# A change to a kernel

A Trainium2 kernel in raw Bass. Each change is traced through the code before it is run; then its result is given, and at the end why.

## The reference

~~~python
import numpy as np
import jax
import jax.numpy as jnp
def _softmax(x, axis=-1):
    return jax.nn.softmax(x, axis=axis)
def _gelu(x):
    return jax.nn.gelu(x, approximate=True)
def _silu(x):
    return jax.nn.silu(x)
def _sigmoid(x):
    return jax.nn.sigmoid(x)
def _layernorm(x, axis=-1, eps=1e-05):
    m = jnp.mean(x, axis=axis, keepdims=True)
    v = jnp.var(x, axis=axis, keepdims=True)
    return (x - m) / jnp.sqrt(v + eps)
def _scatter_add(tgt, idx, src, axis=0):
    return tgt.at[idx].add(src)
def _segment_sum(src, seg, n):
    return jax.ops.segment_sum(src, seg, n)
kernel_name = 'mk_rec_standalone_d1_rec_r8_4c93f6'
def setup_inputs(seed: int=0):
    np.random.seed(seed)
    _w = jnp.asarray
    def _rec_inputs():
        import jax
        import jax.numpy as jnp
        _rk = jax.random.key(seed)
        r_x = jax.random.bernoulli(jax.random.fold_in(_rk, 1), 0.0009984, (1024, 10202)).astype(jnp.float32)
        return r_x
    r_x = _rec_inputs()
    def _L0_rec_setup():
        import jax, jax.numpy as jnp
        import numpy as np
        VOCAB = 10202
        DIM = 32
        BATCH = 512
        key = jax.random.key(seed)
        k1, k2 = jax.random.split(key)
        x = (jax.random.uniform(k1, (BATCH, VOCAB), dtype=jnp.float32) < 0.001).astype(jnp.float32)
        w = jax.random.normal(k2, (VOCAB, DIM), dtype=jnp.float32) * 0.05
        b = jnp.zeros((DIM,), dtype=jnp.float32)
        return {'x': x, 'w': w, 'b': b}
    _L0_rec_all = _L0_rec_setup()
    _L0_rec_in = {k: v for k, v in _L0_rec_all.items() if k in ('w', 'b')}
    del _L0_rec_all
    return {'r_x': r_x, 'L0_rec_w': _L0_rec_in['w'], 'L0_rec_b': _L0_rec_in['b']}
def reference(r_x, L0_rec_w, L0_rec_b):
    import jax
    import jax.numpy as jnp
    def _L0_rec_ref(x, w, b):
        import jax, jax.numpy as jnp
        import numpy as np
        VOCAB = 10202
        DIM = 32
        BATCH = 512
        h = jax.nn.sigmoid(x @ w + b)
        y_pred = jax.nn.sigmoid(h @ w.T)
        return y_pred
    y = _L0_rec_ref(r_x, L0_rec_w, L0_rec_b)
    return y
_drawn_inputs = setup_inputs
def setup_inputs(seed=0):
    import zlib
    import numpy as np
    out = dict(_drawn_inputs(seed))
    spreads = {'L0_rec_b': (0.0, 2.0)}
    factors = {'r_x': 8.0}
    for name, (base, spread) in spreads.items():
        noise = np.random.default_rng([zlib.crc32(name.encode()), seed]).standard_normal(out[name].shape)
        drawn = base * np.exp(spread * noise) if base else spread * noise
        out[name] = jnp.asarray(drawn.astype(out[name].dtype))
    for name, factor in factors.items():
        out[name] = (out[name] * factor).astype(out[name].dtype)
    return out
~~~

## The kernel

This version passes the check below.

~~~python
import concourse.bass as bass
from concourse import mybir
from contextlib import ExitStack
def rec_autoencoder(nc: bass.Bass, x: bass.AP, w: bass.AP, b: bass.AP, y: bass.AP):
    f32 = mybir.dt.float32
    bf16 = mybir.dt.bfloat16
    ALU = mybir.AluOpType
    ACT = mybir.ActivationFunctionType
    ROWS, V = x.shape
    D = w.shape[1]
    P = 128
    GROUPS = P // D
    TILES = ROWS // P
    BLOCKS = -(-V // P)
    LAST = V - (BLOCKS - 1) * P
    ROUND = 4
    ROUNDS = BLOCKS // ROUND
    CHUNK_ROUNDS = 4
    CHUNK = CHUNK_ROUNDS * ROUND * P
    CHUNKS = ROUNDS // CHUNK_ROUNDS
    BANK = 512
    PAIR = 2 * BANK
    PAIRS = -(-V // PAIR)
    STACKED = 3
    BEHIND = 3
    LAG = 2
    TURNED = 4
    FILL = 8
    FILLS = BLOCKS // FILL
    assert V > (PAIRS - 1) * PAIR and BLOCKS % (ROUND * CHUNK_ROUNDS) == 0 and ROUNDS == 2 * PAIRS
    x_tiles = x.rearrange("(t p) v -> t p v", p=P)
    y_tiles = y.rearrange("(t p) v -> t p v", p=P)
    def chunk_cols(c):
        return slice(c * CHUNK, min(V, (c + 1) * CHUNK))
    def pair_cols(k):
        return slice(k * PAIR, min(V, (k + 1) * PAIR))
    ctx = ExitStack()
    with ctx:
        def sb(name, shape, dt=f32):
            return ctx.enter_context(nc.sbuf_tensor(name, shape, dt))
        def pb(name, shape):
            return ctx.enter_context(nc.psum_tensor(name, shape, f32))
        def sem(name):
            return ctx.enter_context(nc.semaphore(name))
        x_sb = sb("x_sb", [P, 2 * CHUNKS, CHUNK])
        y_sb = sb("y_sb", [P, PAIRS, PAIR])
        w_sb = sb("w_sb", [P, BLOCKS, D])
        stack_a = sb("stack_a", [P, BLOCKS * P], bf16)
        stack_b = sb("stack_b", [P, BLOCKS * P], bf16)
        turned = sb("turned", [P, TURNED, ROUND * P])
        quarters = sb("quarters", [P, P])
        h_sb = sb("h_sb", [P, 2, P])
        h_rest = sb("h_rest", [P, P])
        h_mid = sb("h_mid", [P, P], bf16)
        h_a = sb("h_a", [P, 2, P], bf16)
        h_b = sb("h_b", [P, 2, P], bf16)
        bias = sb("bias", [P, 1])
        warm = sb("warm", [1, 1])
        ident = sb("ident", [P, P])
        ident_bf = sb("ident_bf", [P, P], bf16)
        same_d = sb("same_d", [P, P])
        parts = y_sb[:, :, :].rearrange("p a b -> p (a b)").bitcast(bf16)
        part_a = parts[:, 0:BLOCKS * P].rearrange("p (c g d) -> p c g d", g=GROUPS, d=D)
        part_b = parts[:, BLOCKS * P:2 * BLOCKS * P].rearrange("p (c g d) -> p c g d", g=GROUPS, d=D)
        w_rest = stack_b[:, 0:2 * BLOCKS * D].bitcast(f32).rearrange("p (c d) -> p c d", d=D)
        turn_ps = [pb(f"turn_ps{i}", [P, BANK]) for i in range(2)]
        sum_ps = [pb(f"sum_ps{i}", [P, BANK]) for i in range(2)]
        logit_ps = [pb(f"logit_ps{i}", [P, PAIR]) for i in range(2)]
        w_loaded = sem("w_loaded")
        w_padded = sem("w_padded")
        bias_loaded = sem("bias_loaded")
        x_loaded = [sem(f"x_loaded{i}") for i in range(2 * CHUNKS)]
        consts_ready = sem("consts_ready")
        pool_step = sem("pool_step")
        part1_ready = sem("part1_ready")
        rest_ready = sem("rest_ready")
        part2_ready = sem("part2_ready")
        part3_ready = sem("part3_ready")
        part_act = sem("part_act")
        w_turned = sem("w_turned")
        w_stacked_dve = sem("w_stacked_dve")
        w_stacked_act = sem("w_stacked_act")
        round_turned = sem("round_turned")
        round_copied = sem("round_copied")
        round_summed = sem("round_summed")
        quarters_copied = sem("quarters_copied")
        sum_ready = sem("sum_ready")
        h_ready = sem("h_ready")
        h_split = sem("h_split")
        logits_ready = sem("logits_ready")
        probs_ready = sem("probs_ready")
        stored = [sem(f"stored{i}") for i in range(PAIRS)]
        def fill_bank(f):
            return logit_ps[f // 2 % 2][:, :].bitcast(bf16)[:, f % 2 * FILL * P:(f % 2 + 1) * FILL * P]
        def fill_stack(f):
            stack = stack_a if f < FILLS else stack_b
            return stack[:, f % FILLS * FILL * P:(f % FILLS + 1) * FILL * P]
        def fills_after(t, r):
            at = PAIRS * t + r // 2 - BEHIND
            return [2 * at, 2 * at + 1] if r % 2 and 0 <= at < FILLS else []
        block = ctx.enter_context(nc.Block())
        @block.sync
        def _(sp):
            def load(t, parity, c):
                cols = chunk_cols(c)
                slot = parity * CHUNKS + c
                sp.dma_start(x_sb[:, slot, 0:cols.stop - cols.start],
                             x_tiles[t, :, cols]).then_inc(x_loaded[slot], 16)
            def store(t, k):
                cols = pair_cols(k)
                sp.wait_ge(probs_ready, PAIRS * t + k + 1)
                sp.dma_start(y_tiles[t, :, cols],
                             y_sb[:, k, 0:cols.stop - cols.start]).then_inc(stored[k], 16)
            def tile_step(t, parity, loads, stores, late_stores):
                for r in range(ROUNDS):
                    if loads and r % CHUNK_ROUNDS == CHUNK_ROUNDS - 1:
                        sp.wait_ge(round_turned, ROUNDS * t + r + 1)
                        load(t + 2, parity, r // CHUNK_ROUNDS)
                    if r % 2:
                        k = r // 2
                        if k < BEHIND and late_stores:
                            store(t - 2, PAIRS - BEHIND + k)
                        if k >= BEHIND and stores:
                            store(t - 1, k - BEHIND)
            sp.wait_ge(w_padded, 1)
            sp.dma_start(w_sb[:, 0:BLOCKS - 1, :],
                         w[0:(BLOCKS - 1) * P, :].rearrange("(c p) d -> p c d", p=P)).then_inc(w_loaded, 16)
            sp.dma_start(w_sb[0:LAST, BLOCKS - 1, :], w[(BLOCKS - 1) * P:V, :]).then_inc(w_loaded, 16)
            for c in range(CHUNKS):
                load(0, 0, c)
            for g in range(GROUPS):
                sp.dma_start(bias[g * D:(g + 1) * D, 0:1], b.rearrange("(d o) -> d o", o=1)).then_inc(bias_loaded, 16)
            for c in range(CHUNKS):
                load(1, 1, c)
            tile_step(0, 0, True, False, False)
            tile_step(1, 1, True, True, False)
            with sp.Fori(0, (TILES - 4) // 2) as i:
                for e in range(2):
                    tile_step(2 * i + 2 + e, e, True, True, True)
            for t in range(TILES - 2, TILES):
                tile_step(t, t % 2, False, True, True)
            for k in range(BEHIND):
                store(TILES - 2, PAIRS - BEHIND + k)
            for k in range(PAIRS):
                store(TILES - 1, k)
            for k in range(PAIRS):
                sp.wait_ge(stored[k], 16 * TILES)
        @block.gpsimd
        def _(pool):
            steps = [0]
            def step(ins):
                steps[0] += 1
                ins.then_inc(pool_step, 1)
                pool.wait_ge(pool_step, steps[0])
            nc.gpsimd.memset(w_sb[:, BLOCKS - 1, :], 0.0).then_inc(w_padded, 1)
            step(nc.gpsimd.memset(ident[:, :], 0.0))
            step(nc.gpsimd.affine_select(out=ident[:, :], in_=ident[:, :], compare_op=ALU.not_equal, fill=1.0,
                                         base=0, pattern=[[-1, P]], channel_multiplier=1))
            nc.gpsimd.tensor_copy(ident_bf[:, :], ident[:, :])
            step(nc.gpsimd.memset(same_d[:, :], 0.0))
            for g in range(GROUPS):
                v = same_d[:, :].rearrange("p (g d) -> p g d", d=D)
                ins = nc.gpsimd.affine_select(out=v, in_=v, compare_op=ALU.not_equal, fill=1.0,
                                              base=-g * D, pattern=[[0, GROUPS], [-1, D]], channel_multiplier=1)
                if g < GROUPS - 1:
                    step(ins)
            ins.then_inc(consts_ready, 1)
            pool.wait_ge(part2_ready, 1)
            nc.gpsimd.tensor_tensor(part_b[:, :, 0, :], w_rest, part_a[:, :, 1, :], ALU.subtract).then_inc(part3_ready, 1)
            def split_h(t, parity, n, reuse):
                c = [0]
                def then(ins):
                    c[0] += 1
                    ins.then_inc(pool_step, 1)
                    pool.wait_ge(pool_step, n + c[0])
                a, bb, h = h_a[:, parity, :], h_b[:, parity, :], h_sb[:, parity, :]
                pool.wait_ge(h_ready, t + 1)
                if reuse:
                    pool.wait_ge(logits_ready, PAIRS * (t - 1))
                then(nc.gpsimd.tensor_copy(a, h))
                then(nc.gpsimd.tensor_tensor(h_rest[:, :], h, a, ALU.subtract))
                then(nc.gpsimd.tensor_copy(h_mid[:, :], h_rest[:, :]))
                then(nc.gpsimd.tensor_tensor(bb, h_rest[:, :], h_mid[:, :], ALU.subtract))
                nc.gpsimd.tensor_copy(bb[0:D], a[0:D]).then_inc(h_split, 1)
                nc.gpsimd.tensor_copy(bb[2 * D:3 * D], h_mid[2 * D:3 * D, :]).then_inc(h_split, 1)
                nc.gpsimd.tensor_copy(a[2 * D:4 * D], h_mid[2 * D:4 * D, :]).then_inc(h_split, 1)
            STEPS = 4
            base = steps[0]
            for t in range(TILES):
                split_h(t, t % 2, base + STEPS * t, t >= 2)
        @block.scalar
        def _(act):
            def decode(t, k, first):
                cols = pair_cols(k)
                n = cols.stop - cols.start
                act.wait_ge(logits_ready, PAIRS * t + k + 1)
                if not first:
                    act.wait_ge(stored[k], 16 * t)
                nc.scalar.activation(y_sb[:, k, 0:n], logit_ps[k % 2][:, 0:n],
                                     ACT.Sigmoid).then_inc(probs_ready, 1)
            def encode(t, parity, reuse):
                act.wait_ge(sum_ready, t + 1)
                if reuse:
                    act.wait_ge(h_split, STACKED * (t - 1))
                nc.scalar.activation(h_sb[:, parity, :], sum_ps[parity][:, 0:P], ACT.Sigmoid,
                                     bias=bias[:, 0:1]).then_inc(h_ready, 1)
            def fill(f):
                act.wait_ge(w_turned, f + 1)
                nc.scalar.copy(fill_stack(f), fill_bank(f)).then_inc(w_stacked_act, 1)
            def tile_step(t, parity, decodes, late_decodes):
                for k in range(PAIRS):
                    if k == 1:
                        encode(t - 1, parity, late_decodes)
                    if k < BEHIND and late_decodes:
                        decode(t - 2, PAIRS - BEHIND + k, False)
                    if k >= BEHIND and decodes:
                        decode(t - 1, k - BEHIND, not late_decodes)
            act.wait_ge(consts_ready, 1)
            nc.scalar.activation(warm[0:1, 0:1], ident[0:1, 0:1], ACT.Sigmoid)
            act.wait_ge(w_loaded, 32)
            nc.scalar.copy(part_a[:, :, 2, :], w_sb[:, :, :]).then_inc(part_act, 1)
            nc.scalar.copy(part_b[:, :, 1, :], w_sb[:, :, :]).then_inc(part_act, 1)
            act.wait_ge(rest_ready, 1)
            nc.scalar.copy(part_a[:, :, 3, :], w_rest).then_inc(part_act, 1)
            nc.scalar.copy(part_b[:, :, 3, :], w_rest).then_inc(part_act, 1)
            act.wait_ge(part3_ready, 1)
            nc.scalar.copy(part_b[:, :, 2, :], part_b[:, :, 0, :]).then_inc(part_act, 1)
            for f in range(1, 2 * FILLS, 2):
                fill(f)
            act.wait_ge(bias_loaded, 16 * GROUPS)
            for k in range(PAIRS):
                if k == 1:
                    encode(0, 0, False)
                if k >= BEHIND:
                    decode(0, k - BEHIND, True)
            for k in range(PAIRS):
                if k == 1:
                    encode(1, 1, False)
                if k < BEHIND:
                    decode(0, PAIRS - BEHIND + k, True)
                else:
                    decode(1, k - BEHIND, False)
            with act.Fori(0, (TILES - 4) // 2) as i:
                for e in range(2):
                    tile_step(2 * i + 3 + e, e, True, True)
            for t in (TILES - 1,):
                tile_step(t, (t - 1) % 2, True, True)
            decode(TILES - 2, PAIRS - BEHIND, False)
            encode(TILES - 1, (TILES - 1) % 2, True)
            for k in range(PAIRS - BEHIND + 1, PAIRS):
                decode(TILES - 2, k, False)
            for k in range(PAIRS):
                decode(TILES - 1, k, False)
        @block.vector
        def _(dve):
            def copy_round(t, r, first):
                slot = r % TURNED
                dve.wait_ge(round_turned, ROUNDS * t + r + 1)
                if not (first and r < TURNED):
                    dve.wait_ge(round_summed, ROUNDS * t + r + 1 - TURNED)
                if r < ROUNDS - 1:
                    nc.vector.tensor_copy(turned[:, slot, :], turn_ps[r % 2][:, :]).then_inc(round_copied, 1)
                else:
                    full = (ROUND - 1) * P
                    nc.vector.tensor_copy(turned[:, slot, 0:full], turn_ps[r % 2][:, 0:full])
                    nc.vector.tensor_copy(turned[0:LAST, slot, full:], turn_ps[r % 2][0:LAST, full:]).then_inc(round_copied, 1)
            def copy_quarters(t, parity, first):
                dve.wait_ge(round_summed, ROUNDS * (t + 1))
                if not first:
                    dve.wait_ge(sum_ready, t)
                nc.vector.tensor_copy(quarters[:, :], sum_ps[parity][:, 0:P]).then_inc(quarters_copied, 1)
            def tile_step(t, parity, first):
                for r in range(ROUNDS):
                    copy_round(t, r, False)
                    if r == LAG - 1:
                        copy_quarters(t - 1, 1 - parity, first)
            def fill(f):
                dve.wait_ge(w_turned, f + 1)
                nc.vector.tensor_copy(fill_stack(f), fill_bank(f)).then_inc(w_stacked_dve, 1)
            dve.wait_ge(w_loaded, 32)
            nc.vector.tensor_copy(part_a[:, :, 0, :], w_sb[:, :, :]).then_inc(part1_ready, 1)
            dve.wait_ge(part1_ready, 1)
            nc.vector.tensor_tensor(w_rest, w_sb[:, :, :], part_a[:, :, 0, :], ALU.subtract).then_inc(rest_ready, 1)
            for r in range(ROUNDS):
                copy_round(0, r, True)
                if r == 1:
                    dve.wait_ge(rest_ready, 1)
                    nc.vector.tensor_copy(part_a[:, :, 1, :], w_rest).then_inc(part2_ready, 1)
                for f in fills_after(0, r)[0:1]:
                    fill(f)
            for r in range(ROUNDS):
                copy_round(1, r, False)
                if r == LAG - 1:
                    copy_quarters(0, 0, True)
                for f in fills_after(1, r)[0:1]:
                    fill(f)
            with dve.Fori(0, (TILES - 2) // 2) as i:
                for e in range(2):
                    tile_step(2 * i + 2 + e, e, False)
            copy_quarters(TILES - 1, (TILES - 1) % 2, False)
        @block.tensor
        def _(pe):
            def turn(t, parity, r):
                bank = turn_ps[r % 2]
                slot = parity * CHUNKS + r // CHUNK_ROUNDS
                for j in range(ROUND):
                    at = (r % CHUNK_ROUNDS * ROUND + j) * P
                    n = P if (r, j) != (ROUNDS - 1, ROUND - 1) else LAST
                    ins = nc.tensor.transpose(bank[0:n, j * P:(j + 1) * P], x_sb[:, slot, at:at + n], ident[:, :])
                ins.then_inc(round_turned, 1)
            def add_round(parity, r):
                for j in range(ROUND):
                    n = P if (r, j) != (ROUNDS - 1, ROUND - 1) else LAST
                    ins = nc.tensor.matmul(sum_ps[parity][j * D:(j + 1) * D, 0:P], w_sb[0:n, ROUND * r + j, :],
                                           turned[0:n, r % TURNED, j * P:(j + 1) * P],
                                           start=(r == 0), stop=(r == ROUNDS - 1))
                ins.then_inc(round_summed, 1)
            def add_quarters(t, parity):
                pe.wait_ge(quarters_copied, t + 1)
                nc.tensor.matmul(sum_ps[parity][:, 0:P], same_d[:, :], quarters[:, :],
                                 start=True, stop=True).then_inc(sum_ready, 1)
            def decode(t, parity, k, free):
                if k == 0:
                    pe.wait_ge(h_split, STACKED * (t + 1))
                if free:
                    pe.wait_ge(probs_ready, PAIRS * t + k - 1)
                cols = pair_cols(k)
                for at in range(cols.start, cols.stop, BANK):
                    n = min(BANK, cols.stop - at)
                    out = logit_ps[k % 2][:, at - cols.start:at - cols.start + n]
                    nc.tensor.matmul(out, h_a[:, parity, :], stack_a[:, at:at + n], start=True, stop=False)
                    ins = nc.tensor.matmul(out, h_b[:, parity, :], stack_b[:, at:at + n], start=False, stop=True)
                ins.then_inc(logits_ready, 1)
            def fill(f):
                if f == 0:
                    pe.wait_ge(part_act, 3)
                    pe.wait_ge(part2_ready, 1)
                if f == FILLS:
                    pe.wait_ge(part_act, 5)
                    pe.wait_ge(part3_ready, 1)
                if f >= 4:
                    pe.wait_ge(w_stacked_act if f % 2 else w_stacked_dve, f // 2 - 1)
                part = part_a if f < FILLS else part_b
                for j in range(FILL):
                    lhs = part[:, f % FILLS * FILL + j, :, :].rearrange("p g d -> p (g d)")
                    ins = nc.tensor.transpose(fill_bank(f)[:, j * P:(j + 1) * P], lhs, ident_bf[:, :])
                ins.then_inc(w_turned, 1)
            def round_step(t, parity, use, r, started, reuse):
                if r % CHUNK_ROUNDS == 0:
                    pe.wait_ge(x_loaded[parity * CHUNKS + r // CHUNK_ROUNDS], 16 * use)
                if started or r >= LAG:
                    pe.wait_ge(round_copied, ROUNDS * t + r + 1 - LAG)
                turn(t, parity, r)
                if r >= LAG:
                    if r == LAG and reuse:
                        pe.wait_ge(h_ready, t - 1)
                    add_round(parity, r - LAG)
                elif started:
                    add_round(1 - parity, ROUNDS - LAG + r)
                if r == LAG + 1 and started:
                    add_quarters(t - 1, 1 - parity)
            pe.wait_ge(consts_ready, 1)
            for r in range(ROUNDS):
                if r == LAG:
                    pe.wait_ge(w_loaded, 32)
                round_step(0, 0, 1, r, False, False)
                for f in fills_after(0, r):
                    fill(f)
            for r in range(ROUNDS):
                round_step(1, 1, 1, r, True, False)
                for f in fills_after(1, r):
                    fill(f)
                if r % 2 and r // 2 >= BEHIND:
                    if r // 2 == BEHIND:
                        pe.wait_ge(w_stacked_dve, FILLS)
                        pe.wait_ge(w_stacked_act, FILLS)
                    decode(0, 0, r // 2 - BEHIND, r // 2 - BEHIND >= 2)
            with pe.Fori(0, (TILES - 2) // 2) as i:
                for e in range(2):
                    t = 2 * i + 2 + e
                    for r in range(ROUNDS):
                        round_step(t, e, i + 2, r, True, True)
                        if r % 2 and r // 2 < BEHIND:
                            decode(t - 2, e, PAIRS - BEHIND + r // 2, True)
                        if r % 2 and r // 2 >= BEHIND:
                            decode(t - 1, 1 - e, r // 2 - BEHIND, True)
            last = (TILES - 1) % 2
            pe.wait_ge(round_copied, ROUNDS * TILES)
            for r in range(ROUNDS - LAG, ROUNDS):
                add_round(last, r)
            decode(TILES - 2, 1 - last, PAIRS - BEHIND, True)
            add_quarters(TILES - 1, last)
            for k in range(PAIRS - BEHIND + 1, PAIRS):
                decode(TILES - 2, 1 - last, k, True)
            for k in range(PAIRS):
                decode(TILES - 1, last, k, True)
_INS = ['r_x', 'L0_rec_w', 'L0_rec_b']
def kernel(**inputs):
    import numpy as _np
    import concourse.bacc as _bacc
    from concourse import mybir as _mybir
    from concourse.bass_utils import run_bass_kernel_spmd as _run
    nc = _bacc.Bacc("TRN2", target_bir_lowering=False, num_devices=1)
    arrays, args = {}, []
    for name in _INS:
        a = _np.ascontiguousarray(inputs[name])
        arrays[f"in_{name}_dram"] = a
        args.append(nc.dram_tensor(f"in_{name}_dram", a.shape, _mybir.dt.from_np(a.dtype), kind="ExternalInput").ap())
    shape = inputs['r_x'].shape
    args.append(nc.dram_tensor("out_0_dram", shape, _mybir.dt.float32, kind="ExternalOutput").ap())
    rec_autoencoder(nc, *args)
    r = _run(nc, [arrays], core_ids=[0])
    return r.results[0]["out_0_dram"]
~~~

## The check

Each version is built for the chip and then run in the instruction-level simulator with its race detector on. The run must end, and the outputs must be finite and agree with the reference within bounds. A version can fail by a data race, a semaphore race, a deadlock, NaN or inf, wrong values, a read of memory that it has not written, or a refusal by the build. The simulator fills memory that was never written with NaN and refuses most reads of bytes that still belong to an earlier tile.

## Change 1, to the kernel above

~~~diff
--- before.py
+++ after.py
@@ -43,7 +43,7 @@
         def sem(name):
             return ctx.enter_context(nc.semaphore(name))
         x_sb = sb("x_sb", [P, 2 * CHUNKS, CHUNK])
-        y_sb = sb("y_sb", [P, PAIRS, PAIR])
+        y_sb = sb("y_sb", [P, CHUNKS, CHUNK])
         w_sb = sb("w_sb", [P, BLOCKS, D])
         stack_a = sb("stack_a", [P, BLOCKS * P], bf16)
         stack_b = sb("stack_b", [P, BLOCKS * P], bf16)
@@ -89,7 +89,7 @@
         h_split = sem("h_split")
         logits_ready = sem("logits_ready")
         probs_ready = sem("probs_ready")
-        stored = [sem(f"stored{i}") for i in range(PAIRS)]
+        stored = [sem(f"stored{i}") for i in range(CHUNKS)]
         def fill_bank(f):
             return logit_ps[f // 2 % 2][:, :].bitcast(bf16)[:, f % 2 * FILL * P:(f % 2 + 1) * FILL * P]
         def fill_stack(f):
@@ -107,10 +107,11 @@
                 sp.dma_start(x_sb[:, slot, 0:cols.stop - cols.start],
                              x_tiles[t, :, cols]).then_inc(x_loaded[slot], 16)
             def store(t, k):
-                cols = pair_cols(k)
-                sp.wait_ge(probs_ready, PAIRS * t + k + 1)
-                sp.dma_start(y_tiles[t, :, cols],
-                             y_sb[:, k, 0:cols.stop - cols.start]).then_inc(stored[k], 16)
+                if k % 2:
+                    cols = chunk_cols(k // 2)
+                    sp.wait_ge(probs_ready, PAIRS * t + k + 1)
+                    sp.dma_start(y_tiles[t, :, cols],
+                                 y_sb[:, k // 2, 0:cols.stop - cols.start]).then_inc(stored[k // 2], 16)
             def tile_step(t, parity, loads, stores, late_stores):
                 for r in range(ROUNDS):
                     if loads and r % CHUNK_ROUNDS == CHUNK_ROUNDS - 1:
@@ -122,16 +123,9 @@
                             store(t - 2, PAIRS - BEHIND + k)
                         if k >= BEHIND and stores:
                             store(t - 1, k - BEHIND)
-            sp.wait_ge(w_padded, 1)
-            sp.dma_start(w_sb[:, 0:BLOCKS - 1, :],
-                         w[0:(BLOCKS - 1) * P, :].rearrange("(c p) d -> p c d", p=P)).then_inc(w_loaded, 16)
-            sp.dma_start(w_sb[0:LAST, BLOCKS - 1, :], w[(BLOCKS - 1) * P:V, :]).then_inc(w_loaded, 16)
-            for c in range(CHUNKS):
-                load(0, 0, c)
-            for g in range(GROUPS):
-                sp.dma_start(bias[g * D:(g + 1) * D, 0:1], b.rearrange("(d o) -> d o", o=1)).then_inc(bias_loaded, 16)
-            for c in range(CHUNKS):
-                load(1, 1, c)
+            for t in range(2):
+                for c in range(CHUNKS):
+                    load(t, t, c)
             tile_step(0, 0, True, False, False)
             tile_step(1, 1, True, True, False)
             with sp.Fori(0, (TILES - 4) // 2) as i:
@@ -143,8 +137,8 @@
                 store(TILES - 2, PAIRS - BEHIND + k)
             for k in range(PAIRS):
                 store(TILES - 1, k)
-            for k in range(PAIRS):
-                sp.wait_ge(stored[k], 16 * TILES)
+            for c in range(CHUNKS):
+                sp.wait_ge(stored[c], 16 * TILES)
         @block.gpsimd
         def _(pool):
             steps = [0]
@@ -194,9 +188,10 @@
                 cols = pair_cols(k)
                 n = cols.stop - cols.start
                 act.wait_ge(logits_ready, PAIRS * t + k + 1)
-                if not first:
-                    act.wait_ge(stored[k], 16 * t)
-                nc.scalar.activation(y_sb[:, k, 0:n], logit_ps[k % 2][:, 0:n],
+                if not first and k % 2 == 0:
+                    act.wait_ge(stored[k // 2], 16 * t)
+                at = k % 2 * PAIR
+                nc.scalar.activation(y_sb[:, k // 2, at:at + n], logit_ps[k % 2][:, 0:n],
                                      ACT.Sigmoid).then_inc(probs_ready, 1)
             def encode(t, parity, reuse):
                 act.wait_ge(sum_ready, t + 1)
@@ -215,6 +210,12 @@
                         decode(t - 2, PAIRS - BEHIND + k, False)
                     if k >= BEHIND and decodes:
                         decode(t - 1, k - BEHIND, not late_decodes)
+            act.dma_start(w_sb[:, 0:BLOCKS - 1, :],
+                          w[0:(BLOCKS - 1) * P, :].rearrange("(c p) d -> p c d", p=P)).then_inc(w_loaded, 16)
+            act.wait_ge(w_padded, 1)
+            act.dma_start(w_sb[0:LAST, BLOCKS - 1, :], w[(BLOCKS - 1) * P:V, :]).then_inc(w_loaded, 16)
+            for g in range(GROUPS):
+                act.dma_start(bias[g * D:(g + 1) * D, 0:1], b.rearrange("(d o) -> d o", o=1)).then_inc(bias_loaded, 16)
             act.wait_ge(consts_ready, 1)
             nc.scalar.activation(warm[0:1, 0:1], ident[0:1, 0:1], ACT.Sigmoid)
             act.wait_ge(w_loaded, 32)
@@ -277,13 +278,15 @@
             def fill(f):
                 dve.wait_ge(w_turned, f + 1)
                 nc.vector.tensor_copy(fill_stack(f), fill_bank(f)).then_inc(w_stacked_dve, 1)
-            dve.wait_ge(w_loaded, 32)
-            nc.vector.tensor_copy(part_a[:, :, 0, :], w_sb[:, :, :]).then_inc(part1_ready, 1)
-            dve.wait_ge(part1_ready, 1)
-            nc.vector.tensor_tensor(w_rest, w_sb[:, :, :], part_a[:, :, 0, :], ALU.subtract).then_inc(rest_ready, 1)
             for r in range(ROUNDS):
                 copy_round(0, r, True)
-                if r == 1:
+                if r == LAG - 1:
+                    dve.wait_ge(w_loaded, 32)
+                    nc.vector.tensor_copy(part_a[:, :, 0, :], w_sb[:, :, :]).then_inc(part1_ready, 1)
+                    dve.wait_ge(part1_ready, 1)
+                    nc.vector.tensor_tensor(w_rest, w_sb[:, :, :], part_a[:, :, 0, :],
+                                            ALU.subtract).then_inc(rest_ready, 1)
+                if r == 2 * LAG - 1:
                     dve.wait_ge(rest_ready, 1)
                     nc.vector.tensor_copy(part_a[:, :, 1, :], w_rest).then_inc(part2_ready, 1)
                 for f in fills_after(0, r)[0:1]:
~~~

### Trace

1. The diff, hunk by hunk.
 - `y_sb` goes from `[P, PAIRS, PAIR]` to `[P, CHUNKS, CHUNK]`; `parts`, `part_a` and `part_b` alias it.
 - `stored` shrinks from PAIRS to CHUNKS semaphores.
 - `store` acts only for odd k and writes one chunk from slot `k // 2`.
 - SP loses the `w_padded` wait and the `w` and `bias` loads; the two x load loops become one nest.
 - SP's closing waits run over CHUNKS.
 - ACT `decode` waits on `stored[k // 2]` for even k only and writes at offset `k % 2 * PAIR`.
 - ACT gains the two `w` DMAs, a `w_padded` wait between them, and the four bias DMAs.
 - DVE's first split of `w_sb` moves after round 1, and the `part_a[:, :, 1, :]` copy moves from r == 1 to r == 3.

2. Constants. V = 10202 gives BLOCKS = 80, LAST = 10202 - 79*128 = 90, ROUNDS = 20, CHUNK = 4*4*128 = 2048, CHUNKS = 5, PAIRS = 10, TILES = 8, FILLS = 10. `y_sb` was 10*1024 = 10240 words per partition and is now 5*2048 = 10240. As bf16 that is 20480 elements, exactly the 2*80*128 used by `part_a` and `part_b`. The flattening in `parts` stays contiguous, so the space is unchanged.

3. Indices of the new output layout. For k = 0, `decode` writes `y_sb[:, 0, 0:1024]`; k = 1 writes `y_sb[:, 0, 1024:2048]`. For k = 8, slot 4 gets 0:1024. For k = 9, columns 9216:10202 give n = 986, written at 1024:2010. `store(t, 9)` takes `chunk_cols(4)` = 8192:10202, width 2010, and reads `y_sb[:, 4, 0:2010]`. Every byte read was written by those two activations, and the columns match.

4. Does the store see both halves? It waits `probs_ready >= 10t + k + 1` with k odd. `probs_ready` is raised only by ACT decodes, in the order of k, and the Trainium skill's PSUM page says ScalarE's queue is strict FIFO, with engine-attached updates firing at completion. For t = 0, k = 1 the wait is 2, so decodes 0 and 1 have both counted. The even half is covered by the count itself.

5. Is the second half overwritten while the previous tile's store still reads it? Odd k has no wait of its own. In `decode(t, 0)`, `act.wait_ge(stored[0], 16 * t)` is met when the stores of tiles 0..t-1 for chunk 0 have finished; `decode(t, 1)` follows on the same sequencer. The split slots were checked: `decode(t, 6)` is issued with the on-time group, and `decode(t, 7)` is the first late one, so chunk 3's even wait precedes it. For 8 and 9 both are late, in order. Every first-use tile is t = 0 with `first` True; tile 1 passes False and waits 16. The overwrite is ordered.

6. Can two increments on one `stored[c]` be confused? `store(t, k)` needs probs of tile t, which ACT produced only after `stored[c] >= 16t`. So at most one DMA per semaphore is in flight, and 16t means exactly t full stores. The last wait is 16*8 = 128, with one store per chunk per tile: odd k = 1, 3, 5 in the on-time group, 7 and 9 in the late one. In SP's tail, `store(6, 7)` and `store(6, 9)` act, `store(6, 8)` does nothing, and then tile 7 gives five.

7. Does postponing a store make a cycle? `decode(t, 0)` on ACT needs `store(t-1, 1)`, issued by SP in tile_step(t) at r = 9, after load waits of at most `round_turned` 20t + 8. PE emits `decode(t, 0)` in its step t+1, after those rounds. Worst case: `decode(t, 8)` needs `store(t-1, 9)`, issued in SP's tile_step(t+1) at r = 5, after the load wait for 20(t+1) + 4. ACT reaches that decode beside PE's step t+2, r = 3. PE's round 3 of step t+1 depends only on earlier decodes. Tail: `decode(7, 8)` needs `store(6, 9)`, issued before the tile 7 stores. Nothing circles.

8. The `w` loads on ACT. The skill's DMA page lists DMAs issued from ACT as HWDGE, a legal issuer for a plain copy. The first covers blocks 0..78, disjoint from Pool's memset of block 79, so it needs no `w_padded`. The second writes `w_sb[0:90, 79, :]` after `act.wait_ge(w_padded, 1)`; Pool's memset is its first instruction and waits on nothing. All readers wait `w_loaded >= 32`, reachable only when both DMAs have all 16 increments, and that also carries the memset of rows 90..127. The partial-count warning on shared semaphores concerns intermediate values; 32 is the full total. `bias_loaded` is likewise awaited at 64 before `encode(0, ...)`.

9. Does the removed SP `w_padded` wait guard x? The x loads touch only `x_sb`, whose first use has no earlier owner. The nest issues `load(0, 0, c)` then `load(1, 1, c)`, with the same slots 0..4 and 5..9.

10. DVE's new order. Rounds 0 and 1 copy `turn_ps` into slots 0 and 1, needing only PE's transposes, which wait on `x_loaded` and `consts_ready`. At r = 1 DVE waits `w_loaded`, writes `part_a[..0..]`, waits `part1_ready`, and writes `w_rest`; at r = 3 it writes `part_a[..1..]` behind `rest_ready`. The operands of the subtract both start at partition 0. PE at r = 2 waits `w_loaded` and `round_copied >= 1`, which DVE gave before its own wait. DVE round 2 needs `round_turned >= 3`, given by PE's r = 2; round 3 needs 4, for which PE needs `round_copied >= 2`. All are available.

11. Does the later split reach the fills? `fills_after(0, r)` first fires at r = 7. PE's fill 0 waits `part_act >= 3` and `part2_ready >= 1`. DVE gives part2 after round 3, which asks nothing of r = 7; ACT's third copy needs `rest_ready` from DVE's r = 1. Fill 10, at r = 17 (at = 5), waits `part_act` 5 and `part3_ready`, from Pool after `part2_ready`. `w_rest` lies in `stack_b`, first overwritten by fill 10's copy after `w_turned >= 11`, so its readers (ACT, DVE, Pool) are behind those waits.

12. Are the aliased `part_*` bytes dead before the first `y_sb` write? `decode(0, 0)` on PE waits both `w_stacked` counts at 10, so all 20 fills were transposed and copied; `logits_ready` then frees ACT. With chunk slots, k = 0 covers the same first 1024 words as before.

13. Weighing: no step left an open access. The riskiest is the odd-half write of `y_sb` without its own wait, closed by `act.wait_ge(stored[k // 2], 16 * t)` at the preceding even k on the same queue. The forecast is that the version passes.

Verdict before the run: it passes the check (chance of passing: 93 in 100).

### Result

The version passed the check.

## Why change 1 passed

A near version failed with a data race:

~~~text
RaceCondition: Single-core race (core 0)
READ(stack_b) without proper synchronization with prior op WRITE(stack_b) which is DVE instruction #4, but this READ is only synchronized with DVE instructions through #3.
Prior Instruction I-732 : DVE TensorTensor wait:S[part1_ready]>=1 out=[dt.float32@stack_b_set:[[5120, 128], [1, 2560]]] in=[dt.float32@w_sb_set:[[2560, 128], [1, 2560]], dt.bfloat16@y_sb_set:[[20480, 128], [128, 80], [1, 32]]] op=AluOpType.subtract  update:S[rest_ready]++1
Current Instruction I-737 : DVE TensorCopy out=[dt.bfloat16@y_sb_set+32:[[20480, 128], [128, 80], [1, 32]]] in=[dt.float32@stack_b_set:[[5120, 128], [1, 2560]]]  update:S[part2_ready]++1
~~~

From that version to this one:

~~~diff
--- before.py
+++ after.py
@@ -288,4 +288,5 @@
                                             ALU.subtract).then_inc(rest_ready, 1)
                 if r == 2 * LAG - 1:
+                    dve.wait_ge(rest_ready, 1)
                     nc.vector.tensor_copy(part_a[:, :, 1, :], w_rest).then_inc(part2_ready, 1)
                 for f in fills_after(0, r)[0:1]:
~~~

The place most easily broken is DVE's copy of `w_rest` into `part_a[:, :, 1, :]`, which the change moves to `r == 2 * LAG - 1` while the subtract that writes `w_rest` moves to `r == LAG - 1`. It holds because `dve.wait_ge(rest_ready, 1)` still stands directly before the copy, and the subtract's own `then_inc(rest_ready, 1)` meets it.

The near version lacks only that wait. Its message names the pair: I-732, the subtract writing `stack_b` (home of `w_rest`), and I-737, the copy reading it. In DVE order the subtract is #4, after two round copies and the first split. DVE was synchronized only through #3, which is what `dve.wait_ge(part1_ready, 1)` proves. The `round_turned` waits of rounds 2 and 3 do not help: PE gets there on `round_copied` 1 and 2, both from before the subtract.

The deciding rule comes from the message: DVE program order does not order a read after a write. The Trainium skill's VectorE page agrees that a same-engine read-after-write is unsafe, but reports that one intervening DVE op removed the measured staleness. Two round copies intervene here, so harm on a chip is doubtful; not run.

The chunk-wide stores hold through the even-k `stored` wait and the odd-k `probs_ready` count.

The trace in hindsight. The forecast was right. Step 10 decided the place the near run broke: it put the write of `part_a[..1..]` "behind `rest_ready`". Steps 3 to 7 closed the paired stores, and step 8 the loads moved to ACT. Recounted: 2010 columns in the last chunk, 128 for each final `stored` wait, 64 for `bias_loaded`, fill 10 at r = 17. The pass settles, for the simulator only, the doubts about the unwaited odd halves, the deferred stores and the later split.

To carry over. When a producer and its consumer on VectorE are moved apart in a loop, check that a wait or an explicit drain before the consumer still covers the producer, as the wait on `rest_ready` does here; intervening copies and waits met by earlier increments do not satisfy the race detector.
